# A change to a kernel

A Trainium2 kernel in raw Bass. Each change is traced through the code before it is run; then its result is given, and at the end why.

## The inputs

The reference program's inputs, by name, type and shape:

~~~text
x: float32 [6250, 256]
src: int32 [100000]
dst: int32 [100000]
L0_gnn_W_layer: float32 [256, 256]
L0_gnn_b_layer: float32 [256]
L0_gnn_w_a1: float32 [1, 256]
L0_gnn_b_a1: float32 [1]
L0_gnn_w_a2: float32 [1, 256]
L0_gnn_b_a2: float32 [1]
L0_mix_wq: float32 [256, 256]
L0_mix_bq: float32 [256]
L0_mix_wk: float32 [256, 256]
L0_mix_bk: float32 [256]
L0_mix_wv: float32 [256, 256]
L0_mix_bv: float32 [256]
L0_mix_wo: float32 [256, 256]
L0_mix_bo: float32 [256]
L0_ffn_W_fx: float32 [256, 512]
L0_ffn_b_fx: float32 [512]
L0_ffn_W_x: float32 [256, 512]
L0_ffn_b_x: float32 [512]
L0_ffn_W_slice: float32 [64, 64]
L0_ffn_b_slice: float32 [64]
L0_ffn_W_q: float32 [64, 64]
L0_ffn_W_k: float32 [64, 64]
L0_ffn_W_v: float32 [64, 64]
L0_ffn_W_out: float32 [512, 256]
L0_ffn_b_out: float32 [256]
L0_ffn_temperature: float32 [1, 8, 1, 1]
~~~

## The kernel

This version passes the check below. Parts that the changes do not touch are left out, as marked.

~~~python
from contextlib import ExitStack
import concourse.bass as bass
from concourse import mybir
F32 = mybir.dt.float32
I32 = mybir.dt.int32
BF16 = mybir.dt.bfloat16
F16 = mybir.dt.float16
ALU = mybir.AluOpType
ACT = mybir.ActivationFunctionType
AX = mybir.AxisListType.X
N = 6250
D = 256
E = 100000
R = 125
RP = 126
T = N // R
DC = D // 128
# ... lines 18 to 38 left out
LU = 2 * U
TAIL = T % LU or LU
# ... lines 41 to 63 left out
    def take(self, partitions, *shape, dtype=F32):
        n = 1
        for s in shape:
            n *= s
        words = n if dtype in (F32, I32) else (n + 1) // 2
        assert self.at + words <= self.end, (self.at, words, self.end)
        ap = self.tensor[0:partitions, self.at:self.at + words]
        self.at += words
        if dtype != F32:
            ap = ap.bitcast(dtype)
        if len(shape) == 2:
            ap = ap.rearrange("p (a b) -> p a b", a=shape[0])
        if len(shape) == 3:
            ap = ap.rearrange("p (a b c) -> p a b c", a=shape[0], b=shape[1])
        return ap
def bass_gps(nc, x, src, dst, gnn_W, gnn_b, gnn_wa1, gnn_ba1, gnn_wa2, gnn_ba2,
             mix_wq, mix_bq, mix_wk, mix_bk, mix_wv, mix_bv, mix_wo, mix_bo,
             W_fx, b_fx, W_x, b_x, W_slice, b_slice, W_q, W_k, W_v, W_out, b_out, temperature, out):
    ctx = ExitStack()
    with ctx:
        def sem(name):
            return ctx.enter_context(nc.semaphore(name))
        def row(v):
            return v.rearrange("(a d) -> a d", a=1)
        psum = ctx.enter_context(nc.psum_tensor("psum", [128, 8 * 512], F32))
        bank = [psum[:, 512 * i:512 * (i + 1)] for i in range(8)]
        X = ctx.enter_context(nc.sbuf_tensor("X", [R, T, D], F32))
# ... lines 91 to 93 left out
        rest = ctx.enter_context(nc.sbuf_tensor("rest", [128, REST_W], F32))
# ... lines 95 to 100 left out
        ones = keep.take(128, 128)
# ... lines 102 to 113 left out
        ROW_W = D + 3 + 2 * D
        BK_AT, BO_AT = D + 3, 2 * D + 3
        KEPT_AT = REST_W - DC * D - 2 * DC - (ROW_W + 1) // 2
# ... lines 117 to 123 left out
        row3 = kept.take(65, ROW_W, dtype=BF16)[:, 0:ROW_W]
        with ExitStack() as _:
# ... lines 126 to 146 left out
            mean, var, rstd, shift = p.take(R, T), p.take(R, T), p.take(R, T), p.take(R, T)
# ... lines 148 to 162 left out
            row_part = Arena(rest, re_at, a.at).take(65, ROW_W, dtype=BF16)[:, 0:ROW_W]
# ... lines 164 to 196 left out
            masks, coded, csum_made, first_made = sem("masks_and_columns"), sem("coded"), sem("csum_made"), sem("first_made")
            table_part, offsets_made, table_ready, starts_psum = sem("table_part"), sem("offsets_made"), sem("table_ready"), sem("starts_psum")
            ranked, chosen = sem("ranked"), sem("chosen")
            ints, hot_pos, moved_made, placed_psum = (sem(n) for n in ("ints", "hot_pos", "moved_made", "placed_psum"))
            unpacked, segs, slots_ready, edges_ready = sem("unpacked"), sem("segs"), sem("slots_ready"), sem("edges_ready")
# ... lines 202 to 208 stand in the diff
            W_at = b.at
# ... lines 210 to 216 stand in the diff
            UNITS = [[] for _ in range(NB)]
            for t in range(T):
                UNITS[t * NB // T].append(t)
            b = Arena(big, ITEMS * T, weights_at)
            same_head = b.take(128, 128)
            kx = b.take(128, DC, D)
            kxT = b.take(128, DC, D)
            ksum, ksum_col = b.take(1, D), b.take(128, DC)
# ... lines 225 to 232 left out
            prep_psum, WT_done, row_done, va_done = sem("prep_psum"), sem("WT_done"), sem("row_done"), sem("va_done")
            stats_done, std_done, norm_ready = sem("stats_done"), sem("std_done"), sem("norm_ready")
            xn_done, xnT_psum, xnT_done = sem("xn_done"), sem("xnT_psum"), sem("xnT_done")
            h_psum, h_done, a12_done = sem("h_psum"), sem("h_done"), sem("a12_done")
            table_out = [sem("table_out0"), sem("table_out1")]
            k_psum, kr_done, ke_done, ks_done = (sem(n) for n in ("k_psum", "kr_done", "ke_done", "ks_done"))
            kx_psum, ks_summed = sem("kx_psum"), sem("ks_summed")
            head_psum, head_done = sem("head_psum"), sem("head_done")
            xnT_out = [sem("xnT_out0"), sem("xnT_out1")]
            with nc.Block(no_gpsimd_drain=True) as block:
                @block.sync
                def _(sp):
# ... lines 245 to 247 left out
                    with nc.allow_non_contiguous_dma(reason="the last edges, one a partition"):
# ... lines 249 to 252 left out
                    sp.dma_start(groups[0:DUMP].rearrange("g w -> (g w)").rearrange("(p k f) -> p k f", p=128, f=EMPTY_W),
                                 empty.unsqueeze(1).to_broadcast([128, EMPTY_K, EMPTY_W])).then_inc(slots_empty, 16)
                    xv = x.rearrange("(t p) d -> p t d", p=R)
                    for lo, hi in ((0, 112), (112, R)):
                        sp.dma_start(X[lo:hi], xv[lo:hi]).then_inc(x_in, 16)
                    for t in range(T):
                        u = t % 2
                        if t == LATE:
# ... lines 261 to 263 left out
                            sp.dma_start(bv, row(mix_bv)).then_inc(weights_in, 16)
                        sp.wait_ge(xnT_done, t + 1)
                        sp.dma_start(xn_store[t:t + 1].rearrange("c p f -> (c p) f"),
                                     xnT[:, u].rearrange("p c r -> p (c r)")).then_inc(xnT_out[u], 16)
                        sp.wait_ge(h_done, t + 1)
# ... lines 269 to 273 left out
                def _(pool):
# ... lines 275 to 281 left out
                    pool.memset(ones, 1.0).then_inc(pool_made, 1)
# ... lines 283 to 291 left out
                    pool.memset(in_block, 1.0).then_inc(masks, 1)
                    pool.memset(blocks_before, 1.0).then_inc(masks, 1)
                    pool.memset(block_first, 0.0).then_inc(masks, 1)
                    pool.wait_ge(masks, 3)
                    by_block = in_block.rearrange("k (b s) -> k b s", s=SPB)
                    pool.affine_select(out=by_block, in_=by_block, compare_op=ALU.is_ge, fill=0.0, base=0,
                                       pattern=[[-SPB, NB], [0, SPB]], channel_multiplier=1).then_inc(masks, 1)
                    pool.wait_ge(masks, 4)
                    pool.affine_select(out=by_block, in_=by_block, compare_op=ALU.is_ge, fill=0.0, base=SPB - 1,
                                       pattern=[[SPB, NB], [0, SPB]], channel_multiplier=-1).then_inc(masks, 1)
                    before_b = blocks_before.rearrange("k (b s) -> k b s", s=SPB)
                    pool.affine_select(out=before_b, in_=before_b, compare_op=ALU.is_gt, fill=0.0, base=0,
                                       pattern=[[SPB, NB], [0, SPB]], channel_multiplier=-1).then_inc(masks, 1)
                    pool.affine_select(out=block_first, in_=block_first, compare_op=ALU.not_equal, fill=1.0, base=0,
                                       pattern=[[-SPB, NB]], channel_multiplier=1).then_inc(masks, 1)
                    pool.wait_ge(masks, 5)
                    pool.affine_select(out=earlier, in_=in_block, compare_op=ALU.is_gt, fill=0.0, base=0,
                                       pattern=[[1, NS]], channel_multiplier=-1).then_inc(masks, 1)
                    pool.iota(group_row_i, [[1, GC * 64]], base=0, channel_multiplier=0).then_inc(masks, 1)
                    pool.wait_ge(masks, 9)
                    pool.wait_ge(table_ready, 1)
                    pool.tensor_copy(group_row, group_row_i).then_inc(masks, 1)
                    pool.wait_ge(table_part, 6)
                    pool.tensor_scalar(start_col[:, 1, :], start_col[:, 0, :], -GC * 64.0, None, ALU.add).then_inc(masks, 1)
                    pool.tensor_copy(jump_parts[:, :, 0], jump_col).then_inc(masks, 1)
                    pool.wait_ge(masks, 12)
# ... lines 318 to 323 stand in the diff
                            pool.wait_ge(edges_ready, 2 * n + 2)
                        u = n % SLOTS
                        pool.indirect_dma_start(
                            groups, bass.IndirectOffsetOnAxis(ap=slot_buf[:, u, c:c + 1], axis=0),
                            edge_buf[:, u, c * GS:(c + 1) * GS, :].rearrange("p k w -> p (k w)"), None
                        ).then_inc(scattered[u], 16)
                    def k_features(t):
                        u = t % 2
                        pool.wait_ge(ke_done, t + 1)
                        if t >= 2:
                            pool.wait_ge(kx_psum, t - 1)
                        pool.tensor_tensor(ks[:, u, :], re[:, u, 0, :], re[:, u, 1, :], ALU.add).then_inc(ks_done, 1)
# ... lines 336 to 364 left out
                def _(pe):
# ... lines 366 to 374 left out
                    pe.wait_ge(masks, 8)
# ... lines 376 to 379 left out
                    pe.matmul(bank[6][:, 0:T], ones[0:NS, :], first_of, start=True, stop=True)
                    pe.matmul(bank[7][0:NS, 0:T], blocks_before, first_of, start=True, stop=True).then_inc(summed, 1)
                    pe.wait_ge(offsets_made, 4)
                    def ranks(g):
                        if g >= 2:
                            pe.wait_ge(chosen, g - 1)
                        for i in range(2):
# ... lines 387 to 389 left out
                            pick = pick2[:, s % HALF_S:s % HALF_S + 1].to_broadcast([2 * HALF_S, 128])
                            mm = pe.matmul(to, pick, flat((first2, second2)[s // HALF_S]), start=False, stop=True)
                        mm.then_inc(ranked, 1)
                    def turn_starts():
                        pe.transpose(bank[1][0:T + 1, TURNED_AT:TURNED_AT + NS], starts[:, 0, :], ident[0:NS, 0:NS])
                        pe.transpose(bank[1][0:T + 1, TURNED_AT + NS:TURNED_AT + 2 * NS], starts[:, 1, :], ident[0:NS, 0:NS]
                                     ).then_inc(starts_psum, 1)
                    def group_jumps(n):
                        at = STARTS_AT + 2 * GC * (n % 2)
# ... lines 399 to 410 left out
                    def items():
                        pe.wait_ge(item_made, 1)
                        pe.matmul(bank[6][:, 0:ITEMS], item_col.to_broadcast([128, 128]), ident[:, 0:ITEMS], start=True,
                                  stop=True).then_inc(items_psum, 1)
                    def table_weights():
# ... lines 416 to 420 left out
                        for o in range(DC):
                            mm = pe.matmul(bank[7][:, 8:10], gb[:, o:o + 1].to_broadcast([128, 128]), wa[:, o, :],
                                           start=o == 0, stop=o == DC - 1)
                        mm.then_inc(prep_psum, 1)
# ... lines 425 to 428 left out
                        mm.then_inc(prep_psum, 1)
                    def turn(t):
# ... lines 431 to 433 left out
                        for c in range(DC):
                            mm = pe.transpose(bank[0][:, c * R:(c + 1) * R], xn[:, t % 4, c * 128:(c + 1) * 128],
                                              ident[0:R, 0:R])
# ... lines 437 to 455 stand in the diff
                            turn(0)
                        u = t % 2
                        pe.wait_ge(xnT_done, t + 1)
                        pe.matmul(bank[0][0:R, D:2 * D], ones3, row3[:, BK_AT:BK_AT + D], start=True, stop=False)
# ... lines 460 to 472 stand in the diff
                        if t < T - 1:
                            turn(t + 1)
                    for g in range(2):
# ... lines 476 to 482 left out
                    pe.wait_ge(masks, 13)
                    group_jumps(0)
                    for n in range(NB):
# ... lines 486 to 494 left out
                        if n + 1 < NB:
                            ranks(GPB * (n + 1) + 2)
                            ranks(GPB * (n + 1) + 3)
# ... lines 498 to 509 stand in the diff
                    pe.wait_ge(kr_done, 2 * T)
                    for i in range(DC):
                        for c in range(DC):
# ... lines 513 to 519 stand in the diff
                        for d in range(DC):
                            pe.matmul(o, wv[:, d, c * 128:(c + 1) * 128], kxT[:, d, c * 128:(c + 1) * 128],
# ... lines 522 to 528 stand in the diff
                @block.scalar
                def _(act):
                    def chunked(w):
                        return w.rearrange("(c p) n -> p c n", p=128)
                    def column(v):
                        return v.rearrange("(c p) -> p c", p=128)
                    loads = [(W, chunked(gnn_W)), (wa[:, :, 0], column(gnn_wa2.rearrange("a d -> (a d)"))),
# ... lines 536 to 544 stand in the diff
                        for to, of in loads:
                            act.dma_start(to, of).then_inc(weights_in, 16)
                    assert len(loads) == 12
                    by_block = bank[1][0:T + 1, TURNED_AT:TURNED_AT + 2 * NS].rearrange("t (a b s) -> t a b s", a=2, s=SPB)
                    act.wait_ge(starts_psum, 1)
                    act.copy(start_col[:, 0, :], by_block[:, 0, :, 0]).then_inc(table_part, 1)
                    act.copy(jump_col, by_block[:, 1, :, 0]).then_inc(table_part, 1)
                    act.wait_ge(prep_psum, 2)
                    act.copy(WT[:, :, 0:D], bank[0].rearrange("p (c n) -> p c n", c=DC)).then_inc(WT_done, 1)
                    act.wait_ge(stats_done, 1)
                    act.activation(rstd, var, ACT.Sqrt).then_inc(std_done, 1)
                    act.preload_act_table_set("natural_log_exp_and_others")
# ... lines 557 to 563 stand in the diff
                        if t >= 2:
                            act.wait_ge(xnT_out[t % 2], 16 * (t // 2))
                        act.copy(xnT[:, t % 2].rearrange("p c r -> p (c r)"), bank[0][:, 0:DC * R]).then_inc(xnT_done, 1)
                    def key_parts(t):
# ... lines 568 to 574 left out
                        act.activation(below, below, ACT.Exp, scale=-1.0).then_inc(ke_done, 1)
                    def table_rows(t):
                        act.wait_ge(h_psum, t + 1)
                        if t >= 2:
# ... lines 579 to 587 stand in the diff
                            normalise(t + 1)
                        key_parts(t)
                        table_rows(t)
                @block.vector
                def _(dve):
# ... lines 593 to 597 left out
                    def pairs(ap, n, w):
                        return ap.unsqueeze(2).to_broadcast([128, n, w // 2, 2])
                    def names(n, w):
                        return key_iota[:, 0:w].rearrange("p (a b) -> p a b", b=2).unsqueeze(1).to_broadcast(
# ... lines 602 to 611 left out
                    step(dve.tensor_copy(tile2, tile_f.unsqueeze(2).to_broadcast([128, JW, 2])))
# ... lines 613 to 629 left out
                    dve.tensor_copy(low2, low.unsqueeze(2).to_broadcast([128, JW, 2])).then_inc(rk, 1)
                    n[0] += 1
                    step(dve.tensor_tensor(high2, srcf.unsqueeze(2).to_broadcast([128, JW, 2]),
                                           high.unsqueeze(2).to_broadcast([128, JW, 2]), ALU.add))
# ... lines 634 to 644 left out
                    dve.wait_ge(masks, 8)
                    step(dve.tensor_reduce(is_first, block_first, AX, ALU.add))
                    step(dve.tensor_tensor(blk_sum, block_first, iota_r[0:NS, 0:NB], ALU.mult))
                    step(dve.tensor_reduce(blk_dump, blk_sum, AX, ALU.add))
# ... lines 649 to 654 left out
                    step(dve.tensor_tensor_scan(lend, ones[0:NS, 0:T], gcnt, 0.0, ALU.mult, ALU.add))
                    step(dve.tensor_tensor(lstart, lend, gcnt, ALU.subtract))
                    step(dve.scalar_tensor_tensor(pre, lstart, float(GS), bank[1][0:NS, 0:T], ALU.mult, ALU.add))
                    step(dve.tensor_tensor(off_i, run, pre.unsqueeze(1).to_broadcast([NS, SB, T]), ALU.add))
                    step(dve.tensor_scalar(lo_i, off_i, GS - 1, None, ALU.bitwise_and))
                    for to, rows in ((first2, slice(0, HALF_S)), (second2, slice(HALF_S, NS))):
                        n_rows = rows.stop - rows.start
                        dve.tensor_tensor(to[0:n_rows], off_i[rows], lo_i[rows], ALU.subtract).then_inc(offsets_made, 1)
# ... lines 663 to 678 left out
                    step(dve.scalar_tensor_tensor(items_of[:, 1], blocks_2, 2.0, odd_end, ALU.mult, ALU.subtract))
                    step(dve.tensor_scalar(items_of[:, 0], items_of[:, 0], 1.0, None, ALU.add))
                    step(dve.tensor_scalar(items_of[:, 1], items_of[:, 1], -1.0, None, ALU.add))
                    step(dve.tensor_tensor_scan(begun, ones[:, 0:T], chunks, 0.0, ALU.mult, ALU.add))
                    step(dve.tensor_tensor(base_of, begun, chunks, ALU.subtract))
# ... lines 684 to 688 left out
                    step(dve.tensor_tensor(goff, goff, lstart, ALU.subtract))
                    dve.tensor_copy(starts[:, 0, T:T + 1], lend[:, T - 1:T]).then_inc(table_part, 1)
                    dve.tensor_copy(jump[:, 0:1], goff[:, 0:1]).then_inc(table_part, 1)
                    dve.tensor_tensor(jump[:, 1:T], goff[:, 1:T], goff[:, 0:T - 1], ALU.subtract).then_inc(table_part, 1)
                    dve.tensor_tensor(jump[:, T:T + 1], blk_dump, goff[:, T - 1:T], ALU.subtract).then_inc(table_part, 1)
# ... lines 694 to 696 left out
                    dve.tensor_reduce(item_col, item_cmp, AX, ALU.add).then_inc(item_made, 1)
                    def choose(g):
# ... lines 699 to 702 left out
                        dve.tensor_reduce(place[:, 2 * SB * i:2 * SB * (i + 1)].rearrange("p (s j) -> p s j", s=2), two, AX,
                                          ALU.max).then_inc(chosen, 1)
                    def split_places(k):
# ... lines 706 to 712 left out
                        dve.tensor_copy(part2, part_i.unsqueeze(2).to_broadcast([128, BW, 2])).then_inc(ints, 1)
                        dve.tensor_tensor(pos2, pos_a.unsqueeze(2).to_broadcast([128, BW, 2]),
                                          pos_b.unsqueeze(2).to_broadcast([128, BW, 2]), ALU.add).then_inc(ints, 1)
# ... lines 716 to 747 left out
                    def places_of_groups(k):
                        u, at = k % SLOTS, STARTS_AT + 2 * GC * (k % 2)
# ... lines 750 to 755 left out
                        dve.tensor_reduce(seg_sum, bank[1][:, at:at + 2 * GC].rearrange("p (c w) -> p c w", w=2), AX,
# ... lines 757 to 759 left out
                    def item_flags():
# ... lines 761 to 785 left out
                        step(dve.tensor_reduce(scal[:, 0:1], in_use, AX, ALU.add))
                        step(dve.tensor_copy(rounds, scal[:, 0:1]))
                        dve.wait_ge(flags, 9)
                    def statistics(lo, hi):
                        for t in range(lo, hi):
                            dve.bn_stats(stats[:, t, :], X[:, t, :]).then_inc(ra, 1)
                    def bias_rows():
                        m = [0]
                        def part(ins, wait=True):
                            m[0] += 1
                            ins.then_inc(row_done, 1)
                            if wait:
                                dve.wait_ge(row_done, m[0])
                        dve.wait_ge(prep_psum, 1)
                        dve.tensor_copy(WT[:, :, D + 1:D + 3], bank[7][:, 0:2 * DC].rearrange("p (c w) -> p c w", c=DC)
# ... lines 801 to 816 stand in the diff
                        mo, me = stats[:, :, 4], stats[:, :, 1]
                        step(dve.tensor_tensor(mean, me, mo, ALU.add))
                        step(dve.tensor_tensor(shift, me, mo, ALU.subtract))
                        step(dve.tensor_scalar(mean, mean, 0.5, None, ALU.mult))
                        step(dve.tensor_tensor(shift, shift, shift, ALU.mult))
                        step(dve.tensor_tensor(var, stats[:, :, 2], stats[:, :, 5], ALU.add))
                        step(dve.tensor_scalar(var, var, 1.0 / D, LN_EPS, ALU.mult, ALU.add))
                        dve.scalar_tensor_tensor(var, shift, 0.25, var, ALU.mult, ALU.add).then_inc(stats_done, 1)
# ... lines 825 to 827 left out
                        step(dve.tensor_tensor(shift, rstd, rstd, ALU.mult))
                        step(dve.tensor_tensor(shift, shift, var, ALU.mult))
                        step(dve.tensor_scalar(shift, shift, -0.5, 1.5, ALU.mult, ALU.add))
                        step(dve.tensor_tensor(rstd, rstd, shift, ALU.mult))
                        dve.scalar_tensor_tensor(shift, mean, -1.0, rstd, ALU.mult, ALU.mult).then_inc(norm_ready, 1)
# ... lines 833 to 836 left out
                    dve.wait_ge(masks, 13)
# ... lines 838 to 849 left out
                        for i in range(2, GPB if k + 1 < NB else 2):
                            choose(GPB * (k + 1) + i)
                    unpack(NB - 1)
# ... lines 853 to 864 stand in the diff
                    dve.tensor_copy(kxT.rearrange("p c n -> p (c n)"), bank[0][:, :]).then_inc(head_done, 1)
                    dve.tensor_reduce(mins[0:1, 1:2], bank[5][0:1, 0:R], AX, ALU.min).then_inc(head_done, 1)
                    dve.wait_ge(mix_made, 5 + 128 // HD)
                    dve.wait_ge(head_psum, 3)
                    for c in range(DC):
                        dve.tensor_tensor(kvT[:, c, :], bank[3][:, c * 128:(c + 1) * 128], same_head,
                                          ALU.mult).then_inc(head_done, 1)
                    dve.tensor_scalar(a2min, bank[4][:, 0:1], -1.0, None, ALU.add).then_inc(head_done, 1)
                    for c in range(DC):
                        n_heads = HEADS // DC
                        dve.tensor_scalar(head_sums[:, c, n_heads * c:n_heads * (c + 1)], same_head[:, 0:128:HD],
                                          ksum_col[:, c:c + 1], None, ALU.mult).then_inc(head_done, 1)
                    dve.wait_ge(head_psum, 4)
                    dve.tensor_copy(M.rearrange("p c n -> p (c n)"), bank[2][:, :]).then_inc(head_done, 1)
# ... lines 879 to 888 left out
        with ExitStack() as _:
# ... lines 890 to 906 left out
            ones3 = a.take(65, RP, dtype=BF16)
# ... lines 908 to 968 left out
            with nc.Block() as block:
                @block.sync
                def _(sp):
# ... lines 972 to 988 left out
                    with nc.allow_non_contiguous_dma(reason="columns of small vectors"):
# ... lines 990 to 992 left out
                        sp.dma_start(bsl, row(b_slice).to_broadcast([128, G])).then_inc(fw_in, 16)
                        sp.dma_start(temp, temperature.rearrange("a h b c -> (a b c) h").to_broadcast([128, FH])
                                     ).then_inc(fw_in, 16)
                    attention_weights = ((Wfx, W_fx.rearrange("(c p) n -> p c n", p=128)), (bfx, b_fx.rearrange("(h c) -> h c", h=FH)), (Wq, W_q),
                                         (Wk, W_k), (Wv, W_v), (Wo, W_out.rearrange("(h c) d -> c h d", h=FH)),
                                         (bout, row(b_out).to_broadcast([R, D])))
# ... lines 999 to 1012 left out
                def _(pool):
                    more = pool.value_load(rounds, min_val=MIN_ROUNDS, max_val=MAX_ROUNDS)
                    def gather(k, j):
                        u, n, odd = j % U, 2 * k + j // U, j % 2
                        for part, (freed, gathered) in enumerate(((half_used, half_gathered), (used, rest_gathered))):
                            pool.wait_ge(freed[u], n + 1)
                            pool.wait_ge(marked, 2 * (LU * k + j) + part)
                            if part == 0:
                                pool.wait_ge(item_in[u], 32 * (n + 1))
                            pool.tensor_tensor(mark, iota_r[0:1, 0:1], iota_r[0:1, 0:1], ALU.add).then_inc(marked, 1)
                            for q in range(PARTS[part][0], min(PARTS[part][-1] + 1, FRESH[odd])):
# ... lines 1024 to 1035 left out
                def _(pe):
# ... lines 1037 to 1049 left out
                    for h in range(FH):
                        mm = pe.matmul(bank[6][:, h * G:(h + 1) * G], bx[:, h:h + 1].to_broadcast([G, 128]), Wsl,
# ... lines 1052 to 1068 left out
                    for b in range(2):
                        pe.matmul(bank[bSum + b][:, :], zero_row[:, 0:128], zero_row, start=True, stop=False,
                                  skip_group_check=True)
# ... lines 1072 to 1111 left out
                    def logits(n, to=bF, yT=yT):
                        pe.wait_ge(yT_done, n + 1)
                        pe.matmul(bank[to][0:R, :], ones3[:, 0:R], bias3, start=True, stop=False)
# ... lines 1115 to 1123 left out
                    def tokens(n, u, L=L, last=False):
                        for c in range(DC):
                            mm = pe.matmul(bank[bSum + c][:, :], y[:, u, c * 128:(c + 1) * 128], L, start=False, stop=last,
                                           skip_group_check=True)
# ... lines 1128 to 1152 left out
                    def mix(m):
                        pe.wait_ge(qn_done, U + m)
                        pe.matmul(bank[bMix][0:R, MIXED_AT:MIXED_AT + D], ones3[:, 0:R], row3[:, BO_AT:BO_AT + D], start=True,
# ... lines 1156 to 1199 left out
                    last = LU * more + TAIL
                    turn_y(last + 1, (TAIL + 1) % U, bF, 1)
                    logits(last + 1)
                    turn_weights(last, bF2, L2)
                    tokens(last, TAIL % U, L2)
                    turn_weights(last + 1)
                    tokens(last + 1, (TAIL + 1) % U, L, True)
                    pe.wait_ge(sum_psum, last + 2)
                @block.scalar
                def _(act):
                    act.preload_act_table_set("natural_log_exp_and_others")
                    more = act.value_load(rounds, min_val=MIN_ROUNDS, max_val=MAX_ROUNDS)
                    def turned(i):
                        act.wait_ge(s_cm, i)
                        for g, qs in enumerate(TURNS):
                            w = 128 * len(qs)
                            act.wait_ge(v_turned, NG * i + (g + 1))
                            act.copy(own_T[:, g * 1024:g * 1024 + w], bank[bT[g]][0:R].bitcast(BF16)[:, 0:w]
                                     ).then_inc(s_turned, 1)
                    def scores(i, u, part):
                        if part == 0:
                            act.wait_ge(s_most, i)
                        act.wait_ge(s_score, 3 * (i + U - 1) + 1 + 2 * part)
                        for q in PARTS[part]:
                            act.activation(V[:, :, q], O[:, u, q, 0:R], ACT.Copy, scale=score[:, u, q:q + 1]).then_inc(s_v, 1)
                    def turned_y(n, of=bF, yT=yT, freed=0):
                        act.wait_ge(yT_psum, n + 1)
                        act.wait_ge(l_psum, n - freed)
                        act.copy(yT.rearrange("p c r -> p (c r)"), bank[of][:, 0:DC * R]).then_inc(yT_done, 1)
# ... lines 1229 to 1234 left out
                    def turned_inverse(m):
                        act.wait_ge(normT_psum, m)
                        act.copy(normT, bank[bMix][0:HEADS, TURN_AT:TURN_AT + R]).then_inc(normT_done, 1)
                    def keep_weights(n, of=bF, swT=swT, freed=0):
# ... lines 1239 to 1241 left out
                        act.copy(swT.rearrange("p c r -> p (c r)"), bank[of][:, 0:IC * RP]).then_inc(swT_done, 1)
# ... lines 1243 to 1250 left out
                    def normalise(i, u):
# ... lines 1252 to 1254 left out
                        act.activation(y[:, u], X[:, tile, :], ACT.Identity, bias=shift2, scale=scale2).then_inc(y_done, 1)
# ... lines 1256 to 1278 left out
                    act.copy(turned_w.rearrange("c i n -> c (i n)"), bank[7][0:G, 0:3 * G]).then_inc(folded, 1)
                    act.wait_ge(fw_psum, 4)
                    act.copy(Wqk, bank[7][0:G, 256:256 + G]).then_inc(folded, 1)
                    for i in range(IC):
                        act.wait_ge(fw_psum, 5 + i)
                        act.copy(Wvo[:, 2 * i:2 * i + 2, :].rearrange("c h d -> c (h d)"), bank[(0, 1, 2, 7)[i]][0:G, :]
                                 ).then_inc(folded, 1)
                    turned(0)
                    for part in range(2):
                        scores(0, 0, part)
# ... lines 1289 to 1295 left out
                    last = LU * more + TAIL
# ... lines 1297 to 1305 left out
                def _(dve):
# ... lines 1307 to 1320 left out
                    dve.memset(ones3, 1.0).then_inc(fw_done, 1)
# ... lines 1322 to 1331 left out
                    dve.tensor_tensor(base_left, base, base_parts[:, :, 0], ALU.subtract).then_inc(s_base, 1)
# ... lines 1333 to 1335 left out
                    dve.tensor_tensor(base_parts[:, :, 2], base_left, base_parts[:, :, 1], ALU.subtract).then_inc(s_base, 1)
# ... lines 1337 to 1417 left out
                    def add_x(i, tile, final=False):
# ... lines 1419 to 1427 left out
                        dve.bn_stats(stat, X[:, tile, :]).then_inc(ln_step, 1)
# ... lines 1429 to 1452 left out
                    def soft_below(n, of=bF, L=L, freed=0):
                        dve.wait_ge(l_psum, n + 1)
                        dve.tensor_reduce(top, split(bank[of][0:R, :]), AX, ALU.max).then_inc(l_top, 1)
                        dve.wait_ge(l_top, n + 1)
                        dve.wait_ge(sum_psum, n - freed)
                        dve.tensor_tensor(split(L), split(bank[of][0:R, :]), top.unsqueeze(2).to_broadcast([R, FH, G]),
                                          ALU.subtract).then_inc(l_sub, 1)
                    def soft_total(n, L=L):
                        dve.wait_ge(l_exp, n + 1)
                        dve.tensor_reduce(tot, split(L), AX, ALU.add).then_inc(l_tot, 1)
# ... lines 1463 to 1474 left out
                    def mark_rows(i, j, k):
# ... lines 1476 to 1479 left out
                        if odd:
                            dve.tensor_scalar(local[:, Q - 1:Q], codes[:, Q - 1:Q].to_broadcast([128, 1, 2]),
                                              shared_half[:, bass.ds(U * k + j // 2, 1)], None, ALU.subtract).then_inc(s_base, 1)
                        dve.tensor_scalar(local[:, 0:FRESH[odd]], codes[:, 0:FRESH[odd]].to_broadcast([128, FRESH[odd], 2]),
                                          second_half[:, bass.ds(i, 1)], None, ALU.subtract).then_inc(s_local, 1)
# ... lines 1485 to 1492 left out
                    def scores(j, k, part):
# ... lines 1494 to 1500 left out
                        if part and odd:
                            dve.tensor_scalar(score[:, u, hi:Q], before[:, hi:Q, D + 1], a2min, None,
                                              ALU.subtract).then_inc(s_score, 1)
                        dve.tensor_scalar(score[:, u, lo:hi], rows[:, lo:hi, D + 1], a2min, None,
                                          ALU.subtract).then_inc(s_score, 2 if part and not odd else 1)
                    def largest(i):
                        dve.wait_ge(s_v, Q * i + Q)
                        dve.wait_ge(s_mostT, i)
                        dve.tensor_reduce(most, V, AX, ALU.max).then_inc(s_most, 1)
                    def maxima(i):
# ... lines 1511 to 1523 left out
                        dve.tensor_tensor(mo, ls[:, 1:2], ls[:, 0:1], ALU.subtract).then_inc(s_small, 1)
# ... lines 1525 to 1529 left out
                        dve.tensor_tensor(parts[:, 2, 1:2], left, parts[:, 1, 1:2], ALU.subtract).then_inc(s_parts, 1)
                        return tile
                    def exponents(i, u):
# ... lines 1533 to 1540 left out
                        dve.tensor_tensor(z, z, cm_e[:, :, 1], ALU.subtract).then_inc(s_z, 1)
# ... lines 1542 to 1594 left out
                    last = LU * more + TAIL
# ... lines 1596 to 1609 left out
                    dve.wait_ge(sw_out, 16 * last + 32)
# ... lines 1611 to 1615 left out
        with ExitStack() as _:
# ... lines 1617 to 1630 left out
            with nc.Block() as block:
# ... lines 1632 to 1700 left out
                def _(act):
                    act.copy(tokT[:, 1, :], bank[bSum + 1][:, :]).then_inc(ae, 1)
                    act.wait_ge(ap, 2)
                    act.copy(den_row, bank[0][0:G, :]).then_inc(ae, 1)
                    act.wait_ge(ap, 4)
                    act.copy(sA[:, half:], bank[4][0:G, 0:half]).then_inc(ae, 1)
                    act.wait_ge(ad, 8)
                    act.activation(P, P, ACT.Exp, scale=SLICE_SCALE).then_inc(ae, 1)
                    for i in range(IC):
                        act.wait_ge(ap, (6 + i if i < 2 else 7 + i))
                        act.copy(Z[:, 2 * i:2 * i + 2, :].rearrange("k h d -> k (h d)"), bank[4 + i][0:G, :]).then_inc(ae, 1)
# ... lines 1712 to 1721 left out
                def _(dve):
# ... lines 1723 to 1755 left out
                    for t in range(T):
# ... lines 1757 to 1760 left out
                        dve.tensor_tensor(total[:, u], X[:, t, :], bank[t % 4][0:R, 0:D], ALU.add).then_inc(o_sum, 1)
# ... lines 1762 to 1784 left out
~~~

## The check

Each version is built for the chip and then run in the instruction-level simulator with its race detector on. The run must end, and the outputs must be finite and agree with the reference within bounds. A version can fail by a data race, a semaphore race, a deadlock, NaN or inf, wrong values, a read of memory that it has not written, or a refusal by the build. The simulator fills memory that was never written with NaN and refuses most reads of bytes that still belong to an earlier tile. The race detector takes semaphore waits and drains, with what follows from them, as order. Queue order serves between TensorE's matmuls and transposes, except in the row-tile case below; on another engine it does not order a compute instruction's write after an earlier compute instruction's read, whatever the distance. It also counts as data races, when nothing orders them, two engines on one PSUM bank and 32-partition quadrant, reads included; two matmuls from different row tiles of one tiling mode into one bank and quadrant; and two Pool instructions in which different Q7 cores both read or both write the same 16 partitions, the cores being counted from each operand's start partition. A wait on an engine's compute instruction covers its earlier compute instructions. Most reads of SBUF or PSUM bytes last written under another tensor's name are refused, padding included.

## Change 1, to the kernel above

~~~diff
--- before.py
+++ after.py
@@ -202,7 +202,7 @@
             b = Arena(big, later, BIG_W)
             wk = b.take(128, DC, D)
             xn_at = b.at
-            xn = b.take(R, 4, D)
+            xn = b.take(R, 4, D + 1)
             empty = Arena(big, xn_at, b.at).take(128, EMPTY_W, dtype=I32)
             ks = b.take(R, 2, D)
             WT = b.take(128, DC, D + 3)
@@ -210,7 +210,7 @@
             ht = b.take(R, 2, TW + 1)
             W = Arena(big, W_at, b.at).take(128, DC, D)
             xnT = b.take(128, 2, DC, R)
-            brow = b.take(65, ROW_W)
+            brow = b.take(R, ROW_W)
             ones3 = b.take(65, R, dtype=BF16)[:, 0:R]
             wa, gb, ba = b.take(128, DC, 2), b.take(128, DC), b.take(128, 2)
             TURNED_AT, STARTS_AT, ROW_STEPS, KSUM_AT = 256, 384, 10, 260
@@ -318,6 +318,7 @@
                     pool.tensor_tensor(jump_parts[:, :, 1], jump_col, jump_parts[:, :, 0], ALU.subtract).then_inc(masks, 1)
                     pool.wait_ge(slots_empty, 16)
                     pool.wait_ge(hot_done, NB)
+                    pool.memset(xn[:, :, D], 1.0).then_inc(masks, 1)
                     def scatter(n, c):
                         if c == 0:
                             pool.wait_ge(slots_ready, n + 1)
@@ -437,19 +438,18 @@
                         mm.then_inc(xnT_psum, 1)
                     def key_products(t):
                         pe.wait_ge(ks_done, t + 1)
-                        for c in range(DC):
-                            mm = pe.matmul(bank[6][:, c * D:(c + 1) * D], ks[:, t % 2, c * 128:(c + 1) * 128], xn[:, t % 4, :],
-                                           start=t == 0 and c == 0, stop=t == T - 1, skip_group_check=True)
-                        mm.then_inc(kx_psum, 1)
-                    def key_sums(t):
+                        pe.matmul(bank[6][:, 0:D + 1], ks[:, t % 2, 0:128], xn[:, t % 4, :], start=t == 0, stop=t == T - 1,
+                                  skip_group_check=True)
+                        pe.matmul(bank[6][:, D + 1:2 * D], ks[:, t % 2, 128:2 * 128], xn[:, t % 4, 0:D - 1], start=False,
+                                  stop=t == T - 1, skip_group_check=True).then_inc(kx_psum, 1)
+                    def last_columns(t):
                         pe.wait_ge(ks_done, t + 1)
-                        for c in range(DC):
-                            mm = pe.matmul(bank[7][:, KSUM_AT + DC * t + c:KSUM_AT + DC * t + c + 1],
-                                           ks[:, t % 2, c * 128:(c + 1) * 128], ones[0:R, 0:1], start=True, stop=True)
-                        mm.then_inc(ks_summed, 1)
+                        pe.matmul(bank[7][:, KSUM_AT + 2 * t:KSUM_AT + 2 * t + 2], ks[:, t % 2, 128:2 * 128],
+                                  xn[:, t % 4, D - 1:D + 1], start=True, stop=True).then_inc(ks_summed, 1)
                     def unit(t):
                         if t == 0:
                             pe.wait_ge(items_copied, 1)
+                            pe.wait_ge(masks, 14)
                             pe.wait_ge(WT_done, 1)
                             pe.wait_ge(row_done, ROW_STEPS)
                             pe.wait_ge(va_done, 3)
@@ -460,13 +460,12 @@
                         for c in range(DC):
                             mm = pe.matmul(bank[0][0:R, D:2 * D], xnT[:, u, c, :], wk[:, c, :], start=False, stop=c == DC - 1)
                         mm.then_inc(k_psum, 1)
-                        if t:
-                            pe.wait_ge(a12_done, t)
+                        pe.wait_ge(a12_done, 2 * t + 1)
                         if t >= 2:
-                            key_sums(t - 2)
-                        pe.matmul(bank[7][0:R, 0:D + 3], ones3, row3[:, 0:D + 3], start=True, stop=False)
+                            last_columns(t - 2)
                         for c in range(DC):
-                            mm = pe.matmul(bank[7][0:R, 0:D + 3], xnT[:, u, c, :], WT[:, c, :], start=False, stop=c == DC - 1)
+                            mm = pe.matmul(bank[7][0:R, 0:D + 3], xnT[:, u, c, :], WT[:, c, :], start=False, stop=c == DC - 1,
+                                           skip_group_check=True)
                         mm.then_inc(h_psum, 1)
                         if t >= 2:
                             key_products(t - 2)
@@ -498,12 +497,12 @@
                         for t in UNITS[n][-1:]:
                             unit(t)
                         put(n, 1)
-                    pe.wait_ge(a12_done, T)
+                    pe.wait_ge(a12_done, 2 * T)
                     for t in range(T - 2, T):
-                        key_sums(t)
+                        last_columns(t)
                         key_products(t)
                     pe.wait_ge(chosen, NB * GPB)
-                    pe.wait_ge(head_done, 3)
+                    pe.wait_ge(head_done, 6)
                     for c in range(DC):
                         mm = pe.matmul(bank[2][0:1, c * 128:(c + 1) * 128], ksum_col[:, c:c + 1], ident, start=True, stop=True)
                     mm.then_inc(head_psum, 1)
@@ -513,7 +512,7 @@
                             pe.transpose(bank[0][:, (c * DC + i) * 128:(c * DC + i + 1) * 128],
                                          kx[:, i, c * 128:(c + 1) * 128], ident)
                     pe.transpose(bank[5][0:1, 0:R], mins[0:R, 0:1], ident[0:R, 0:R]).then_inc(head_psum, 1)
-                    pe.wait_ge(head_done, 6)
+                    pe.wait_ge(head_done, 9)
                     pe.wait_ge(weights_in, 16 * 15)
                     for c in range(DC):
                         o = bank[3][:, c * 128:(c + 1) * 128]
@@ -522,7 +521,7 @@
                                       start=d == 0, stop=False)
                         pe.matmul(o, bv[:, c * 128:(c + 1) * 128], ksum[:, c * 128:(c + 1) * 128], start=False, stop=True)
                     pe.matmul(bank[4][:, 0:1], ones[0:1, :], mins[0:1, 1:2], start=True, stop=True).then_inc(head_psum, 1)
-                    pe.wait_ge(head_done, 8)
+                    pe.wait_ge(head_done, 11)
                     for c in range(DC):
                         mm = pe.matmul(bank[2][:, c * D:(c + 1) * D], kvT[:, c, :], wo[:, c, :], start=True, stop=True)
                     mm.then_inc(head_psum, 1)
@@ -536,9 +535,9 @@
                              (wa[:, :, 1], column(gnn_wa1.rearrange("a d -> (a d)"))),
                              (gb, column(gnn_b)), (ba[:, 0:1], row(gnn_ba2).to_broadcast([128, 1])),
                              (ba[:, 1:2], row(gnn_ba1).to_broadcast([128, 1])),
-                             (brow[:, 0:D], row(gnn_b).to_broadcast([65, D])),
-                             (brow[:, BK_AT:BK_AT + D], row(mix_bk).to_broadcast([65, D])),
-                             (brow[:, BO_AT:BO_AT + D], row(mix_bo).to_broadcast([65, D])),
+                             (brow[:, 0:D], row(gnn_b).to_broadcast([R, D])),
+                             (brow[0:65, BK_AT:BK_AT + D], row(mix_bk).to_broadcast([65, D])),
+                             (brow[0:65, BO_AT:BO_AT + D], row(mix_bo).to_broadcast([65, D])),
                              (wk, chunked(mix_wk)),
                              (wq, chunked(mix_wq)), (bq, column(mix_bq))]
                     with nc.allow_non_contiguous_dma(reason="columns of small vectors"):
@@ -557,7 +556,7 @@
                     def normalise(t):
                         if t >= 4:
                             act.wait_ge(kx_psum, t - 3)
-                        act.activation(xn[:, t % 4, :], X[:, t, :], ACT.Identity, bias=shift[:, t:t + 1],
+                        act.activation(xn[:, t % 4, 0:D], X[:, t, :], ACT.Identity, bias=shift[:, t:t + 1],
                                        scale=rstd[:, t:t + 1]).then_inc(xn_done, 1)
                     def turned(t):
                         act.wait_ge(xnT_psum, t + 1)
@@ -579,9 +578,18 @@
                             act.wait_ge(table_out[t % 2], 16 * (t // 2))
                         act.copy(ht[:, t % 2, :], bank[7][0:R, 0:D + 3]).then_inc(h_done, 1)
                         act.copy(A12[:, t, :], bank[7][0:R, D + 1:D + 3]).then_inc(a12_done, 1)
+                        if t < T - 1:
+                            act.wait_ge(h_done, t + 1)
+                            act.wait_ge(a12_done, 2 * t + 2)
+                            table_bias()
+                    def table_bias():
+                        act.copy(bank[7][0:R, 0:D + 3], brow[:, 0:D + 3]).then_inc(a12_done, 1)
                     act.wait_ge(norm_ready, 1)
                     act.wait_ge(slots_empty, 16)
                     normalise(0)
+                    act.wait_ge(row_done, ROW_STEPS)
+                    act.wait_ge(prep_psum, 2)
+                    table_bias()
                     for t in range(T):
                         turned(t)
                         if t < T - 1:
@@ -801,16 +809,16 @@
                                         ).then_inc(va_done, 1)
                         dve.memset(WT[:, :, D], 0.0).then_inc(va_done, 1)
                         dve.tensor_scalar(bq1, bq, 1.0, None, ALU.add).then_inc(va_done, 1)
-                        part(dve.tensor_tensor(brow[:, D + 1:D + 3], bank[7][0:65, 8:10], ba[0:65], ALU.add), False)
+                        part(dve.tensor_tensor(brow[:, D + 1:D + 3], bank[7][0:R, 8:10], ba[0:R], ALU.add), False)
                         part(dve.memset(brow[:, D:D + 1], 1.0), False)
                         part(dve.memset(ones3, 1.0), False)
                         part(dve.memset(row3, 0.0))
-                        part(dve.tensor_copy(row_part, brow), False)
-                        part(dve.tensor_copy(row3[0:1], brow[0:1]))
-                        part(dve.tensor_tensor(brow, brow, row_part, ALU.subtract))
-                        part(dve.tensor_copy(row_part, brow), False)
-                        part(dve.tensor_copy(row3[32:33], brow[32:33]))
-                        part(dve.tensor_tensor(row3[64:65], brow[64:65], row_part[64:65], ALU.subtract))
+                        part(dve.tensor_copy(row_part[:, BK_AT:], brow[0:65, BK_AT:]), False)
+                        part(dve.tensor_copy(row3[0:1, BK_AT:], brow[0:1, BK_AT:]))
+                        part(dve.tensor_tensor(brow[0:65, BK_AT:], brow[0:65, BK_AT:], row_part[:, BK_AT:], ALU.subtract))
+                        part(dve.tensor_copy(row_part[:, BK_AT:], brow[0:65, BK_AT:]), False)
+                        part(dve.tensor_copy(row3[32:33, BK_AT:], brow[32:33, BK_AT:]))
+                        part(dve.tensor_tensor(row3[64:65, BK_AT:], brow[64:65, BK_AT:], row_part[64:65, BK_AT:], ALU.subtract))
                         assert m[0] == ROW_STEPS
                     def normalisers():
                         dve.wait_ge(ra, T)
@@ -853,12 +861,15 @@
                     dve.wait_ge(edges_ready, 2 * NB)
                     dve.wait_ge(flags, 9)
                     dve.wait_ge(kx_psum, T)
-                    dve.tensor_copy(kx.rearrange("p c n -> p (c n)"), bank[6][:, :]).then_inc(head_done, 1)
-                    dve.wait_ge(a12_done, T)
+                    dve.tensor_copy(kx[:, 0, :], bank[6][:, 0:D]).then_inc(head_done, 1)
+                    dve.tensor_copy(kx[:, 1, 0:D - 1], bank[6][:, D + 1:2 * D]).then_inc(head_done, 1)
+                    dve.tensor_copy(ksum_col[:, 0:1], bank[6][:, D:D + 1]).then_inc(head_done, 1)
+                    dve.wait_ge(a12_done, 2 * T)
                     dve.tensor_reduce(mins[0:R, 0:1], A12[:, :, 0], AX, ALU.min).then_inc(head_done, 1)
                     dve.wait_ge(ks_summed, T)
-                    dve.tensor_reduce(ksum_col, bank[7][:, KSUM_AT:KSUM_AT + DC * T].rearrange("p (t c) -> p c t", c=DC), AX,
-                                      ALU.add).then_inc(head_done, 1)
+                    last = bank[7][:, KSUM_AT:KSUM_AT + 2 * T].rearrange("p (t c) -> p c t", c=2)
+                    dve.tensor_reduce(kx[:, 1, D - 1:D], last[:, 0], AX, ALU.add).then_inc(head_done, 1)
+                    dve.tensor_reduce(ksum_col[:, 1:2], last[:, 1], AX, ALU.add).then_inc(head_done, 1)
                     dve.wait_ge(head_psum, 1)
                     dve.tensor_copy(ksum, bank[2][0:1, 0:D]).then_inc(head_done, 1)
                     dve.wait_ge(head_psum, 2)
~~~

### Trace

1. Hunks in order.
   - `xn` slots widen to `D + 1`, and `brow` goes from 65 to R partitions.
   - Pool adds `pool.memset(xn[:, :, D], 1.0)` on `masks`.
   - PE: `key_products` rewrites bank 6. `last_columns` replaces `key_sums` in bank 7. `unit` waits `masks` 14 and `a12_done` 2t+1. The ones3/row3 bias matmul into bank 7 is gone, so the h matmuls are all `start=False`.
   - The tail waits become `a12_done` 2T and `head_done` 6, 9, 11.
   - ACT: the `gnn_b` load writes `brow` on R partitions, `normalise` writes `0:D`, and the new `table_bias` copies `brow` into bank 7.
   - DVE: `row_part` and `row3` are restricted to `BK_AT:`, and the tail gathers `kx` and `ksum_col` in pieces.

2. Widths and owners. `xn` grows by 4 words a partition and `brow` keeps its words per partition, so the growth is small. `empty` aliases `xn`; the new memset follows `pool.wait_ge(slots_empty, 16)`, by which time the DMA has read it. `normalise` writes columns 0:D only, so column D keeps 1.0 in all four slots. `masks` reaches 13 at line 318 and 14 at the memset. PE waits 14 before its first product, so the ones are written before they are read.

3. Could the 14 wait hang? Pool reaches the memset after `hot_done` NB, whose increments are left out. That wait already stood ahead of `k_features`, and with several tiles in the first block unit(2) needs `ks_done` 1 from it. Nothing printed makes it depend on unit(0), so no cycle is visible.

4. `key_products` in bank 6 at t=0: the first matmul has `start=True` on columns 0:257 and clears the bank's bits in all four quadrants. The second, `start=False` on 257:512, finds its bits clear and overwrites. At t=1 and t=49 both add. N is 257 and 255, under 512. Column 256 of bank 6 is the key sum of the first half. This one is sound.

5. `a12_done` count. The initial `table_bias()` gives 1. Each `table_rows(t)` adds 1 and, for t<49, the bias adds 1. Before unit t the value is 2t+1: 1 at t=0, 5 at t=2, 99 at t=49; the end is 100 = 2T. All increments come from ACT. ACT overwrites bank 7 only after its waits on `h_done` t+1 and `a12_done` 2t+2, so the two readers have completed. PE touches bank 7 only after 2t+1. The h matmul's `h_psum` is issued after `last_columns(t-2)`, so ACT's next access follows both. No bank collision arises here.

6. The first bias: ACT waits `row_done` 10 and `prep_psum` 2. DVE's bank 7 reads, `bank[7][0:R, 8:10]` and the WT copy, come before the last `row_done` increment. `brow` columns 0:D arrive by DMA; D is memset; D+1:D+3 come from `ba`. The later DVE steps alter `brow` from `BK_AT` = 259 on, outside 0:259. ordering closes.

7. Does PE add to the ACT-written bias? The Trainium skill's PSUM page states that ScalarE and VectorE writes neither set nor clear the written bits, and that a matmul without `first_mm` adds where the bit is set and overwrites where it is clear. So the bits in bank 7, columns 0:259, must be set before each h matmul.

8. Middle trip, t=2. PE runs `pe.wait_ge(a12_done, 2 * t + 1)`, hence the bias for tile 2 is in the bank. Next `last_columns(0)` issues `pe.matmul(bank[7][:, KSUM_AT + 2 * t:KSUM_AT + 2 * t + 2], ..., start=True, stop=True)`, writing columns 260:262 on 128 partitions. By the same page a `first_mm` matmul clears the bits of the whole 2 KiB bank in every quadrant it writes. Columns 0:259 now have clear bits while holding the bias.

9. The next instruction is the c=0 h matmul into `bank[7][0:R, 0:D + 3]` with `start=False`. It finds clear bits, overwrites the bias, and sets the bits; c=1 then adds. Tile 2's rows therefore come out without any bias. In the old code the ones3 matmul with `start=True` came after `key_sums` and put the bias in through PE, so this order was harmless. `skip_group_check=True` silences a check on groups and does not restore the bits.

10. Other trips. At t=1 no clear lies between: unit(0) set bits 0:259, so the bias is added. At t=0 the last bank 7 matmuls are the prep ones, whose `start=o == 0` at columns 8:10 clears the bank; later lines 425-428 are left out, yet unless they write all of 0:259 most of the bias is lost too. At t=2 through 49 the loss is certain: 48 of 50 tiles.

11. What is lost: `gnn_b` in 0:D, the constant 1.0 in column D (`part(dve.memset(brow[:, D:D + 1], 1.0), False)`, while WT column D is memset to 0.0), and the attention biases in D+1:D+3. Column D becomes 0 in most table rows. If it serves as a softmax denominator, a division by zero could give inf; the division is in lines left out, and a guard there would keep the division itself finite. The features lack `gnn_b` in either case.

12. Tail counts. DVE's `head_done`: two `kx` copies, `ksum_col`, mins, `kx` last column, `ksum_col` second give 6; ksum 7, kxT 8, mins 9; two kvT 11. PE's waits 6, 9, 11 match. `KSUM_AT + 2 * T` = 360 lies in the bank, and the data of `last_columns` survives because only bits are cleared. ACT's 0:259 copies leave 260:360 alone.

13. Weighing: the synchronisation, counts and operands close. The lost bias in bank 7 is certain on every schedule, since both matmuls stand in PE order. It raises no error by itself, and the table is wrong for at least 48 tiles. Finite wrong outputs are the likeliest appearance, with NaN or inf through a zeroed column D the main alternative. The forecast is failure by wrong values.

Verdict before the run: it gives wrong values (chance of passing: 4 in 100).

### Result

The version produced NaN or inf.

~~~text
NonfiniteError: rest has 102 nonfinite elements, 13.600000000000001%
~~~

## Trying a fix

Steps 7 to 10 found it: bank 7 has clear bits under the ACT bias. Column D then stays 0, likely the divisor behind the 102 nonfinite elements in `rest`. One opening matmul must set the bits of columns 0:259 before `table_bias`, and `last_columns` must clear nothing.

~~~diff
--- before.py
+++ after.py
@@ -446,5 +446,6 @@
                         pe.wait_ge(ks_done, t + 1)
                         pe.matmul(bank[7][:, KSUM_AT + 2 * t:KSUM_AT + 2 * t + 2], ks[:, t % 2, 128:2 * 128],
-                                  xn[:, t % 4, D - 1:D + 1], start=True, stop=True).then_inc(ks_summed, 1)
+                                  xn[:, t % 4, D - 1:D + 1], start=False, stop=True,
+                                  skip_group_check=True).then_inc(ks_summed, 1)
                     def unit(t):
                         if t == 0:
@@ -454,4 +455,5 @@
                             pe.wait_ge(row_done, ROW_STEPS)
                             pe.wait_ge(va_done, 3)
+                            pe.matmul(bank[7][0:R, 0:D + 3], ones3, row3[:, 0:D + 3], start=True, stop=True)
                             turn(0)
                         u = t % 2
@@ -589,5 +591,5 @@
                     normalise(0)
                     act.wait_ge(row_done, ROW_STEPS)
-                    act.wait_ge(prep_psum, 2)
+                    act.wait_ge(xnT_psum, 1)
                     table_bias()
                     for t in range(T):
~~~

The opening matmul sets bits on columns 0:259 and leaves 260:360 clear in all four quadrants, so h matmuls add to the bias and each `last_columns` overwrites its fresh pair. `xnT_psum` 1 puts the opening before ACT's first bias; `turned(0)` needed that wait anyway, so no cycle appears. The remaining risk is an unprinted bank 7 matmul with `start=True` between units, or a hidden second fault. A pass is likely. Chance of passing: 86 in 100.

The patched version passed the check.

The run confirms that the patched version passes; it was not run on a chip. The patch cures the fault and keeps the ScalarE bias and the two-column sums. It adds one matmul at the start, and the first `table_bias` now waits for tile 0's transposes. The two bank 7 hunks and the new wait were tested only together. The divisor is a guess at left-out lines, as the try's "likely" says.

## Why change 1 failed

The deciding rule is on the Trainium skill's PSUM page: a matmul that starts a group clears the written bits over its whole bank in each quadrant it writes, and a ScalarE write sets none of them. Before the change the bias came from PE itself, in a `start=True` matmul after the key sums. By that page a trn2 chip would lose the bias too, with no error from the hardware (not run).

The trace in hindsight. Steps 7 to 11 reached the cause. Step 13 went wrong: it called finite outputs the likeliest appearance and NaN or inf the alternative, without a printed line in favour of finiteness. Step 11 had already quoted the evidence against it: `part(dve.memset(brow[:, D:D + 1], 1.0), False)`, with column D of WT memset to 0.0. A column whose 1 comes from the bias alone turns to exactly 0, not to a slightly wrong number. Such a column is natural as a count or denominator, so the non-finite outcome deserved the first rank, although the division is not printed.

The recounts hold: `a12_done` 2t+1 and 2T = 100, `head_done` 6, 9 and 11, `KSUM_AT + 2 * T` = 360, and 48 tiles certain. Step 10's doubt about tile 0 is met in the patched version too: its opening matmul over columns 0:259 sets the bits after the prep matmuls.

To carry over. When a bias moves from a matmul to a ScalarE or VectorE write in PSUM, list every `start=True` matmul in that bank and its quadrants between the write and the accumulating matmul, and check which bits were set before. If the bias alone supplies a constant 1, ask whether losing it leaves an exact zero that is later divided by.
